# A change to a kernel

A Trainium2 kernel in Tile. Each change is traced through the code before it is run; then its result is given, and at the end why.

## The inputs

The reference program's inputs, by name, type and shape:

~~~text
x: float32 [1250, 768]
src: int32 [20000]
dst: int32 [20000]
L0_gnn_norm_g: float32 [768]
L0_gnn_norm_b: float32 [768]
L0_gnn_W1: float32 [768, 768]
L0_gnn_a_src1: float32 [4, 192]
L0_gnn_a_dst1: float32 [4, 192]
L0_gnn_b1: float32 [768]
L0_gnn_W2: float32 [768, 192]
L0_gnn_a_src2: float32 [2, 96]
L0_gnn_a_dst2: float32 [2, 96]
L0_gnn_b2: float32 [192]
L0_gnn_Wu: float32 [960, 768]
L0_gnn_bu: float32 [768]
L0_mix_w_qkv: float32 [768, 2304]
L0_mix_w_proj: float32 [768, 768]
L0_mix_b_proj: float32 [768]
L0_ffn_router_w: float32 [768, 8]
L0_ffn_w_gate: float32 [8, 768, 768]
L0_ffn_w_up: float32 [8, 768, 768]
L0_ffn_w_down: float32 [8, 768, 768]
L0_ffn_ws_gate: float32 [768, 384]
L0_ffn_ws_up: float32 [768, 384]
L0_ffn_ws_down: float32 [384, 768]
L0_ffn_sg_w: float32 [768, 1]
L0_ffn_sg_b: float32 [1]
~~~

## The kernel

This version passes the check below. Parts that the changes do not touch are left out, as marked.

~~~python
from contextlib import ExitStack
import concourse.bass as bass
import concourse.tile as tile
from concourse import mybir
from concourse.masks import make_identity
from concourse._compat import with_exitstack
F32 = mybir.dt.float32
F16 = mybir.dt.float16
BF16 = mybir.dt.bfloat16
I8 = mybir.dt.int8
I16 = mybir.dt.int16
I32 = mybir.dt.int32
AF = mybir.ActivationFunctionType
ALU = mybir.AluOpType
AX = mybir.AxisListType
PSUM = bass.MemoryType.PSUM
P = 128
TP = 125
NT = 10
N = TP * NT
D = 768
KD = D // P
HALF = D // 2
CHUNKS = [(0, 375), (375, 375), (750, 500)]
EPS = 1e-5
SLOPE = 0.2
H1, C1 = 4, 192
H2, C2 = 2, 96
NH, HD = 12, 64
NPAIR = NH // 2
NE, HID, HS = 8, 768, 384
ECH = 160
CB, CW = 50, 50
HT = NT
PART = 64
NPART = P // PART
NBLK = -(-((NE - 2) * NPART - 2 * (-N // PART)) // NPART)
NSURE = -(-(2 * N + NE * PART // 2) // P)
NSLOT = NBLK * P
CO = H2 * (C2 + 1) + 2 * H2
CG = CO + 2
TINY = 2.0 ** -64
def part_bcast(ap, parts, n):
    return bass.AP(tensor=ap.tensor, offset=ap.offset, ap=[[0, parts], [1, n]])
@with_exitstack
def gps_block(ctx: ExitStack, tc: tile.TileContext, x, src, dst, norm_g, norm_b, W1, a_src1, a_dst1, b1,
# ... lines 47 to 49 left out
    const = ctx.enter_context(tc.tile_pool(name="const", bufs=1, reuse_waits="tile"))
    big = ctx.enter_context(tc.tile_pool(name="big", bufs=1, reuse_waits="tile"))
    dram = ctx.enter_context(tc.tile_pool(name="slots", bufs=1, space=bass.MemoryType.DRAM))
    xd = dram.tile([N, D], F32, name="xd")
    who = dram.tile([NSLOT, 1], I32, name="who")
    ys = dram.tile([NSLOT, D], F32, name="ys")
    xd_t = xd.rearrange("(t p) d -> t p d", p=TP)
    who_b = who.rearrange("(b p) o -> b (p o)", p=P)
    who_p = who.rearrange("(b p) o -> p (b o)", p=P)
    ys_b = ys.rearrange("(b p) d -> b p d", p=P)
    acc = big.tile([TP, NT, D], F32, name="acc")
    x_t = x.rearrange("(t p) d -> p t d", p=TP)
    ident = const.tile([P, P], F32, name="ident")
    make_identity(nc, ident)
    pair_mask = const.tile([P, P], F32, name="pair_mask")
# ... lines 65 to 67 left out
    sgb = const.tile([TP, 1], F32, name="sgb")
    b1w2 = const.tile([TP, CO], F32, name="b1w2")
    ctx_g = ExitStack()
    h1pool = ExitStack()
    h1p = h1pool.enter_context(tc.tile_pool(name="h1p", bufs=1, side="right", reuse_waits="tile"))
    G = h1p.tile([TP, NT, H1, CG], F32, name="G")
    s1 = h1p.tile([TP, NT, 2, H1], F32, name="s1")
    edpool = ExitStack()
    edp = edpool.enter_context(tc.tile_pool(name="edges", bufs=1, side="right", reuse_waits="tile"))
    wg = edp.tile([P, KD, H1 * CG], F32, name="wg")
    steps16 = edp.tile([TP, 2 * CB * HT], F16, name="steps16")
    nc.gpsimd.iota(steps16, pattern=[[1, 2 * CB * HT]], base=0, channel_multiplier=0,
                   allow_small_or_imprecise_dtypes=True)
    ident16 = edp.tile([TP, TP], F16, name="ident16")
    nc.gpsimd.tensor_copy(ident16, ident[:TP, :TP])
    lo = edp.tile([TP, ECH], F32, name="lo")
    lo16 = edp.tile([TP, ECH], F16, name="lo16")
    key = edp.tile([TP, ECH], F32, name="key")
    rel = edp.tile([TP, ECH], F32, name="rel")
    bw = edp.tile([TP, 2, 2 * CG], F32, name="bw")
    bias = edp.tile([TP, 2, HALF], F32, name="bias")
    turned_ = ExitStack()
    xnp = turned_.enter_context(tc.tile_pool(name="xnp", bufs=1, reuse_waits="tile"))
    xnT = xnp.tile([P, KD, N], F32, name="xnT")
    def rsqrt(pool, ve, n, name):
        s = pool.tile([TP, 3, n], F32, name=f"{name}_rs", tag=f"rs{n}")
        r, q, y = (s[:, i, :] for i in range(3))
        nc.scalar.activation(r, ve, AF.Sqrt)
        nc.vector.reciprocal(y, r)
        nc.vector.tensor_mul(q, y, y)
        nc.vector.tensor_mul(q, q, ve)
        nc.vector.tensor_scalar(q, q, -0.5, 1.5, op0=ALU.mult, op1=ALU.add)
        nc.vector.tensor_mul(r, q, y)
        return r
    def moments(pool, srcs, name):
        n = len(srcs)
        mv = pool.tile([TP, n, 2], F32, name=f"{name}_mv", tag=f"mv{n}")
        for i, a in enumerate(srcs):
            st = pool.tile([TP, 2, 6], F32, name=f"{name}_st", tag="ln_st", bufs=4)
            for s in range(2):
                nc.vector.bn_stats(st[:, s, :], a[:, s * HALF:(s + 1) * HALF])
            nc.vector.bn_aggr(mv[:, i, :], st)
        ve = pool.tile([TP, n], F32, name=f"{name}_ve", tag=f"ve{n}")
        nc.vector.tensor_scalar(ve, mv[:, :, 1], EPS, None, op0=ALU.add)
        return mv, rsqrt(pool, ve, n, name)
    tokp = ExitStack()
    p1w_ = tokp.enter_context(tc.tile_pool(name="tokw", bufs=2, side="right", reuse_waits="tile"))
    def norm(t0):
        mv, r = moments(p1w_, [acc[:, t, :] for t in range(t0, t0 + 2)], f"ln1_{t0}")
        ve2 = p1w_.tile([TP, 2], F32, name="ve2")
        nc.vector.tensor_mul(ve2, r, r)
        nc.vector.tensor_mul(ve2, ve2, mv[:, :, 1])
        nc.vector.tensor_scalar(ve2, ve2, EPS, None, op0=ALU.add)
        return mv, r, rsqrt(p1w_, ve2, 2, f"ln2_{t0}")
    with tc.tile_pool(name="ph1", bufs=1, reuse_waits="tile") as p1, tc.tile_pool(name="ph1w", bufs=2, reuse_waits="tile") as p1w, \
            tc.tile_pool(name="ph1ps", bufs=2, space=PSUM, reuse_waits="tile") as ps:
        w2 = p1.tile([C2, 2 * H1, H2 * C2], F32, name="w2")
        nc.sync.dma_start(w2, W2.rearrange("(k p) f -> p k f", p=C2))
        w1_t = W1.rearrange("(k p) f -> p k f", p=P)
        wub = p1.tile([C2, H2, D], F32, name="wub0")
        w1s, w1d = [], []
        for k0 in range(0, KD, 2):
            w1 = p1w.tile([P, 2, D], F32, name="w1", bufs=3)
# ... lines 131 to 133 left out
        for t in range(NT):
            get = nc.gpsimd.dma_start(acc[:, t, :], x_t[:, t, :])
            if t == 0:
                tc.add_manual_dep(get.ins, w1d[1].ins.name, mybir.DependencyInfo(
                    mybir.DependencyClass.Sync, mybir.DependencyReason.DATA), reason="queue order")
        nc.sync.dma_start(wub, Wu[D:D + H2 * C2, :].rearrange("(k p) f -> p k f", p=C2))
        ends_i = p1.tile([ECH // 2, 2, 2 * TP], I32, name="ends_i")
        nc.sync.dma_start(ends_i[:, 0, :], src.rearrange("(r e) -> r e", e=2 * TP))
        nc.sync.dma_start(ends_i[:, 1, :], dst.rearrange("(r e) -> r e", e=2 * TP))
        ra = p1.tile([KD, P], F32, name="ra")
        rb = p1.tile([3 * 2 * H1 + H2, C2], F32, name="rb")
# ... lines 145 to 148 left out
        a2 = p1.tile([C2, 2, H2 * C2], F32, name="a2")
        nc.scalar.dma_start(a2[:, 0, :], part_bcast(a_src2, C2, H2 * C2))
        nc.scalar.dma_start(a2[:, 1, :], part_bcast(a_dst2, C2, H2 * C2))
        nbb = p1.tile([C2, D], F32, name="nbb")
        nc.scalar.dma_start(nbb, part_bcast(norm_b, C2, D))
        br = p1.tile([2, D], F32, name="br")
# ... lines 155 to 157 left out
        def turned(rows, n, w, name):
            pt = ps.tile([P, 4, P], F32, name=f"p_{name}", tag="tr")
            nc.tensor.transpose(pt[:w, 0, :n], rows, ident[:n, :n])
            c = p1.tile([w, n], F32, name=name)
            nc.scalar.copy(c, pt[:w, 0, :n])
            return c
        bc = turned(rb, 3 * 2 * H1 + H2, C2, "bc")
        gb = turned(ra, KD, P, "gb")
        w2x = p1.tile([C2, 2 * H1, CG], F32, name="w2x")
# ... lines 167 to 169 left out
        for j in range(2):
            o = H2 * (C2 + 1) + j * H2
            for k0 in range(0, 2 * H1, 4):
                pr = p1w.tile([C2, 4, H2, C2], F32, name="pr")
# ... lines 174 to 178 left out
        bw1 = p1.tile([C2, KD, 2 * H1], F32, name="bw1")
        for k in range(KD):
            wt = p1w.tile([C2, 2 * H1, P], F32, name="wt")
            for j0 in range(0, 2 * H1, 4):
                pt = ps.tile([P, 4, P], F32, name="p_w1", tag="tr")
# ... lines 184 to 186 left out
            wb1 = p1w.tile([C2, 2 * H1, P], F32, name="wb1", bufs=1)
            nc.vector.tensor_mul(wb1, wt, nbb[:, None, k * P:(k + 1) * P].to_broadcast([C2, 2 * H1, P]))
            nc.vector.tensor_reduce(bw1[:, k, :], wb1, axis=AX.X, op=ALU.add)
            pm = ps.tile([P, 2, 512], F32, name="p_wg", tag="mm", bufs=3)
# ... lines 191 to 197 left out
        bws = p1.tile([C2, 2 * H1], F32, name="bws")
        nc.vector.tensor_reduce(bws, bw1.rearrange("p k j -> p j k"), axis=AX.X, op=ALU.add)
        pb = ps.tile([TP, 2, 512], F32, name="pb", tag="mm", bufs=3)
# ... lines 201 to 206 left out
        ones = p1.tile([P, TP], F32, name="ones")
        nc.gpsimd.memset(ones, 1.0)
        pb2 = ps.tile([TP, 2, 512], F32, name="pb2", tag="mm", bufs=3)
# ... lines 210 to 216 left out
        pb3 = ps.tile([TP, 2, 512], F32, name="pb3", tag="mm", bufs=3)
# ... lines 218 to 224 left out
        src_f = p1.tile([TP, ECH], F32, name="src_f")
        dst_f = p1.tile([TP, ECH], F32, name="dst_f")
        ends_f = p1.tile([ECH // 2, 2, 2 * TP], F32, name="ends_f")
        nc.gpsimd.tensor_copy(ends_f, ends_i)
        for i, cols in enumerate((src_f, dst_f)):
            pe = ps.tile([P, 4, P], F32, name="pe", tag="tr")
# ... lines 231 to 234 left out
        hi = p1.tile([TP, ECH], F32, name="hi")
        nc.vector.tensor_scalar(hi, src_f, float(TP), None, op0=ALU.is_ge)
# ... lines 237 to 241 left out
        base = p1.tile([TP, ECH], F32, name="base")
        nc.gpsimd.iota(base, pattern=[[TP * HT, ECH // 16], [8 * HT, 16]], base=-22 * HT, channel_multiplier=0,
                       allow_small_or_imprecise_dtypes=True)
        nc.vector.tensor_sub(rel, key, base)
    def weights(dst_tile, w):
        nc.sync.dma_start(dst_tile, w.rearrange("(k p) f -> p k f", p=P))
    early = turned_.enter_context(tc.tile_pool(name="early", bufs=1, reuse_waits="tile"))
    gp = ctx_g.enter_context(tc.tile_pool(name="graph", bufs=1, reuse_waits="tile"))
    cntT = gp.tile([TP, NT, N], I16, name="cntT")
    absent = gp.tile([TP, NT, N], I8, name="absent")
    kv_t = w_qkv.rearrange("(k p) (j f) -> p k j f", p=P, j=3)
    wkv0 = early.tile([P, KD, 2, 2 * P], F32, name="wkv0", tag="early")
    for j in range(2):
        nc.sync.dma_start(wkv0[:, :, j, :], kv_t[:, :, j + 1, 0:2 * P])
    with tc.tile_pool(name="cnt", bufs=1, reuse_waits="tile") as cp, \
            tc.tile_pool(name="tokps", bufs=2, space=PSUM, reuse_waits="tile") as ps, \
            tc.tile_pool(name="cntps", bufs=3, space=PSUM, reuse_waits="tile") as pcp:
        zero = cp.tile([P, D], F32, name="zero")
        nc.gpsimd.memset(zero, 0.0)
        nc.sync.dma_start(who_b, zero[:NBLK, :P].bitcast(I32))
        for j in range(NSURE, NBLK):
            nc.sync.dma_start(ys_b[j], zero)
        off = cp.tile([TP, ECH], F32, name="off")
        nc.vector.tensor_scalar(off, rel, 0.0, None, op0=ALU.is_lt)
        nc.vector.scalar_tensor_tensor(off, rel, float(CW * HT), off, op0=ALU.is_ge, op1=ALU.add)
        offs = cp.tile([TP, 2], F32, name="offs")
        nc.vector.tensor_reduce(offs[:, 0:1], off, axis=AX.X, op=ALU.add)
        nc.vector.memset(offs[:, 1:2], 1.0)
        po = ps.tile([P, 4, P], F32, name="po", tag="tr")
        nc.tensor.matmul(po[0:1, 0, 0:1], offs[:, 0:1], offs[:, 1:2], start=True, stop=True)
        off_i = cp.tile([1, 1], I32, name="off_i")
        nc.vector.tensor_copy(off_i, po[0:1, 0, 0:1])
        NB = N // CB
        BC = CB * HT
        firsts = [c // 16 * TP + c % 16 * 8 - 22 for c in range(ECH)]
        reach = [range(max(f, 0) // CB, (min(f + CW, N) - 1) // CB + 1) for f in firsts]
        wide = [cp.tile([TP, 2 * BC], F16, name=f"wide{i}") for i in range(6)]
        for w in wide:
            nc.gpsimd.memset(w[:, BC:], 0.0)
        def counted(b, pc):
            nc.scalar.copy(cntT[:, :, b * CB:(b + 1) * CB], pc[:, :BC].rearrange("p (d h) -> p h d", h=HT))
            for t in range(NT):
                if b * CB < (t + 1) * TP <= (b + 1) * CB:
                    there(t)
        def there(t):
            tok = slice(t * TP, (t + 1) * TP)
            nc.vector.tensor_tensor(cntT[:, t, tok], cntT[:, t, tok], ident[:TP, :TP], ALU.add)
            c16 = c16s[t % 2]
            nc.scalar.copy(c16, cntT[:, :, tok])
            for s0 in range(0, NT, 5):
                pt = ps.tile([P, 8, P], F16, name="ptc", tag="tr")
                for i in range(5):
                    nc.tensor.transpose(pt[:TP, i, :TP], c16[:, s0 + i, :], ident16)
                nc.vector.tensor_scalar(absent[:, t, s0 * TP:(s0 + 5) * TP].rearrange("p (s q) -> p s q", s=5),
                                        pt[:TP, 0:5, :TP], 0.0, -1.0, op0=ALU.is_equal, op1=ALU.mult)
        c16s = [cp.tile([TP, NT, TP], F16, name=f"c16_{i}") for i in range(2)]
        def chunks():
            LB = 8
            open_ = {}
            for c in range(ECH):
                if c % LB == 0:
                    los = cp.tile([TP, LB, TP], F16, name="los", bufs=2)
# ... lines 304 to 307 left out
                for b in reach[c]:
                    new = b not in open_
                    if new:
                        open_[b] = pcp.tile([TP, 512], F32, name="pc")
# ... lines 312 to 320 left out
        for t0 in range(0, NT, 2):
# ... lines 322 to 325 left out
            for i, t in enumerate(ts):
                tok = slice(t * TP, (t + 1) * TP)
                xn = p1w_.tile([TP, D], F32, name="xn")
                nc.vector.tensor_scalar(xn, acc[:, t, :], mv[:, i, 0:1], r[:, i:i + 1], op0=ALU.subtract, op1=ALU.mult)
                nc.gpsimd.tensor_add(acc[:, t, :], acc[:, t, :], bias.rearrange("p s d -> p (s d)"))
                for k0 in range(0, KD, 3):
                    pt = ps.tile([P, 4, P], F32, name="pt", tag="tr")
# ... lines 333 to 335 left out
                for s in range(2):
                    ph = ps.tile([TP, 512], F32, name="ph", tag="mm", bufs=3)
# ... lines 338 to 348 left out
        lof = [cp.tile([TP, TP], F16, name=f"lof{i}") for i in range(2)]
        relg = cp.tile([TP, ECH], F32, name="relg")
        n_off = nc.values_load(off_i[0:1, 0:1], min_val=0, max_val=2 * TP * ECH)
        with tc.If(n_off > 0):
            for b0 in range(0, NB, 2):
                bs = range(b0, min(b0 + 2, NB))
                nc.vector.tensor_scalar(relg, key, float(-b0 * BC), None, op0=ALU.add)
                pcs = [pcp.tile([TP, 512], F32, name="pc") for _ in bs]
# ... lines 357 to 366 left out
    p3 = ctx_g.enter_context(tc.tile_pool(name="gat", bufs=1, reuse_waits="tile"))
    pmx = ctx_g.enter_context(tc.tile_pool(name="gatmax", bufs=2, reuse_waits="tile"))
    ps_m = ctx_g.enter_context(tc.tile_pool(name="gatps", bufs=2, space=PSUM, reuse_waits="tile"))
    W = N // 2
    NH2 = NT // 2
    SPLIT = [(0, W // 2), (W // 2, W - W // 2)]
    def rows(cols, n, name, scale=1.0):
        r = p3.tile([8, N], F32, name=name, tag="rows")
        for j, (c0, cw) in enumerate(CHUNKS):
            pt = ps_m.tile([P, 512], F32, name="m_row", tag="m")
            for i in range(cw // TP):
                nc.tensor.transpose(pt[:n, i * TP:(i + 1) * TP], cols[:, c0 // TP + i, :], ident[:TP, :TP])
            nc.scalar.activation(r[:n, c0:c0 + cw], pt[:n, :cw], AF.Copy, scale=scale)
        d = dram.tile([n, N], F32, name=f"{name}_d")
        nc.gpsimd.dma_start(d, r[:n, :])
        return d
    class Largest:
        def __init__(self, name, ss, sd, H):
            self.name, self.ss, self.sd, self.H = name, ss, sd, H
            self.srow = rows(ss, H, f"{name}_srow", TINY)
            self.mx = p3.tile([TP, NT, H], F32, name=f"{name}_mx")
        def head(self, h):
            self.ssb = pmx.tile([TP, N], F32, name="ssb")
            nc.gpsimd.dma_start(self.ssb, bass.AP(tensor=self.srow.tensor, offset=self.srow.offset + h * N,
                                                ap=[[0, TP], [1, N]]))
        def tile(self, h, dt):
            junk = pmx.tile([TP, N], BF16, name="junk", bufs=1)
            nc.vector.tensor_tensor_reduce(out=junk, in0=self.ssb, in1=absent[:, dt, :], scale=1.0,
                                           scalar=-3.0e38, op0=ALU.add, op1=ALU.max,
                                           accum_out=self.mx[:, dt, h:h + 1])
        def columns(self):
            name, H, ss, sd = self.name, self.H, self.ss, self.sd
            z = p3.tile([TP, NT, H], F32, name=f"{name}_z")
            nc.vector.scalar_tensor_tensor(z, self.mx, 1.0 / TINY, sd, op0=ALU.mult, op1=ALU.add)
            em = p3.tile([TP, NT, H], F32, name=f"{name}_em")
            nc.vector.scalar_tensor_tensor(em, z, SLOPE, z, op0=ALU.mult, op1=ALU.max)
            rc = p3.tile([TP, NT, 2 * H], F32, name=f"{name}_rc")
            nc.vector.tensor_sub(rc[:, :, 0:H], sd, em)
            nc.vector.scalar_tensor_tensor(rc[:, :, H:2 * H], sd, SLOPE, em, op0=ALU.mult, op1=ALU.subtract)
            ss02 = p3.tile([TP, NT, H], F32, name=f"{name}_ss02")
            nc.vector.tensor_scalar(ss02, ss, SLOPE, None, op0=ALU.mult)
            return ss02, rows(rc, 2 * H, f"{name}_rrow")
    with tc.tile_pool(name="ph2", bufs=1, reuse_waits="tile") as p2:
        first = Largest("g1", s1[:, :, 0, :], s1[:, :, 1, :], H1)
        wp = p2.tile([P, KD, D], F32, name="wp")
        weights(wp, w_proj)
        kvb = p2.tile([P, NPAIR, 2, P], F32, name="kvb")
        def elu1(pool, dst_tile, ps_in, shape, tag):
            e = pool.tile(shape, F32, name=f"e_{tag}", tag=f"e_{tag}{shape[1]}")
            nc.scalar.activation(e, ps_in, AF.Exp)
            r = pool.tile(shape, F32, name=f"r_{tag}", tag=f"r_{tag}{shape[1]}")
            nc.scalar.activation(r, ps_in, AF.Relu)
            nc.vector.scalar_tensor_tensor(dst_tile, e, 1.0, r, op0=ALU.min, op1=ALU.add)
        with tc.tile_pool(name="kvw", bufs=2, side="right", reuse_waits="tile") as p2w, tc.tile_pool(name="kvps", bufs=2, space=PSUM, reuse_waits="tile") as ps:
            vss = [p2w.tile([TP, 2, P + 1], F32, name=f"vs{i}", bufs=1) for i in range(3)]
# ... lines 422 to 424 left out
            for pr in range(0, NPAIR, 2):
                wkv = wkv0
                if pr > 0:
                    wkv = (p2w if pr == 2 else early).tile([P, KD, 2, 2 * P], F32, name=f"wkv{pr}", bufs=1,
# ... lines 429 to 431 left out
                pkv = [ps.tile([P, P + 1], F32, name=f"pkv{i}", bufs=1) for i in range(2)]
                for t in range(NT):
                    tok = slice(t * TP, (t + 1) * TP)
                    pp = ps.tile([TP, 2, 2 * P], F32, name="pp", bufs=3)
                    for k in range(KD):
                        nc.tensor.matmul(pp, xnT[:, k, tok], wkv[:, k, :, :], start=(k == 0), stop=(k == KD - 1))
                    ks = p2w.tile([TP, 2 * P], F32, name="ks")
# ... lines 439 to 443 left out
                    for h, dt in todo[:2]:
                        if dt == 0:
                            first.head(h)
                        first.tile(h, dt)
                    del todo[:2]
                for i in range(2):
                    kvs = p2w.tile([P, P + 1], F32, name="kvs")
# ... lines 451 to 454 left out
        with tc.tile_pool(name="qw", bufs=2, reuse_waits="tile") as p2w, tc.tile_pool(name="qps", bufs=2, space=PSUM, reuse_waits="tile") as ps:
            for t0, qt in ((0, 4), (4, 4), (8, 2)):
                qw = qt * TP
                tok = slice(t0 * TP, t0 * TP + qw)
                at = early.tile([P, KD, 2, 2 * P], F32, name="at", tag="early").rearrange("p k j f -> p k (j f)")
                for pr in range(NPAIR):
                    wq = p2w.tile([P, KD, P], F32, name="wq")
                    nc.sync.dma_start(wq, w_qkv[:, pr * P:(pr + 1) * P].rearrange("(k p) f -> p k f", p=P))
                    pq = ps.tile([P, 512], F32, name="pq")
                    for k in range(KD):
                        nc.tensor.matmul(pq[:, :qw], wq[:, k, :], xnT[:, k, tok], start=(k == 0), stop=(k == KD - 1))
                    qs = p2w.tile([P, 4 * TP], F32, name="qs")
                    elu1(p2w, qs[:, :qw], pq[:, :qw], [P, qw], "q")
                    pn = [ps.tile([P, 512], F32, name=f"pn{j}", bufs=1) for j in range(2)]
                    for j in (1, 0):
                        nc.tensor.matmul(pn[j][:, :qw], kvb[:, pr, j, :], qs[:, :qw], start=True, stop=True)
                    z = p2w.tile([P, 4 * TP], F32, name="z", bufs=1)
                    nc.vector.reciprocal(z[:, :qw], pn[1][:, :qw])
                    nc.vector.tensor_mul(at[:, pr, :qw], pn[0][:, :qw], z[:, :qw])
                for i in range(qt):
                    pu = ps.tile([TP, 2, 512], F32, name="pu2", bufs=1)
# ... lines 476 to 481 left out
    def attend(pw, ss, ss02, rrow, H, begin, step, finish, fill=lambda half: None):
        for half in range(2):
            for h in range(H):
                r = pmx.tile([TP, 2, W], F32, name="r", tag="ssb")
# ... lines 486 to 488 left out
                for st in range(NT):
                    ea = pw.tile([TP, W], F32, name="ea", bufs=2)
                    nc.scalar.activation(ea, r[:, 0, :], AF.Exp, bias=ss[:, st, h:h + 1])
                    eb = pw.tile([TP, W], F32, name="eb", bufs=2)
                    nc.scalar.activation(eb, r[:, 1, :], AF.Exp, bias=ss02[:, st, h:h + 1])
                    nc.vector.tensor_max(ea, ea, eb)
                    u = pw.tile([TP, W], F32, name="u", bufs=3)
# ... lines 496 to 500 left out
    wu0 = early.tile([P, KD, 2, 2 * P], F32, name="wu0", tag="early").rearrange("p k j f -> p k (j f)")[:, :, :HALF]
    wu_t = Wu[0:D, :].rearrange("(k p) f -> p k f", p=P)
    nc.sync.dma_start(wu0, wu_t[:, :, :HALF])
    with tc.tile_pool(name="h2p", bufs=1, reuse_waits="tile") as hp, tc.tile_pool(name="gatw", bufs=2, reuse_waits="tile") as pw:
        h2 = hp.tile([TP, NT, CO], F32, name="h2")
        with tc.tile_pool(name="g1ps", bufs=NH2, space=PSUM, reuse_waits="tile") as ps_a:
            def step1(pa, st, h, u):
                for i in range(NH2):
                    nc.tensor.matmul(pa[i][:, :CO + 1], u[:, i * TP:(i + 1) * TP], G[:, st, h, :CO + 1],
                                     start=(st == 0), stop=(st == NT - 1))
            def finish1(pa, half, h):
                for i in range(NH2):
                    t = half * NH2 + i
                    rd = pw.tile([TP, 1], F32, name="rd")
                    nc.vector.reciprocal(rd, pa[i][:, CO:CO + 1])
                    nc.vector.scalar_tensor_tensor(h2[:, t, :], pa[i][:, :CO], rd, b1w2 if h == 0 else h2[:, t, :],
                                                   op0=ALU.mult, op1=ALU.add)
            attend(pw, s1[:, :, 0, :], ss02, rrow, H1,
                   lambda: [ps_a.tile([TP, 512], F32, name="pa") for _ in range(NH2)], step1, finish1)
        h1pool.close()
        fp = ctx.enter_context(tc.tile_pool(name="ffn", bufs=1, side="right", reuse_waits="tile"))
        g2 = fp.tile([TP, NT, 2], F32, name="g2")
        al = fp.tile([TP, NT], F32, name="al")
        slot = fp.tile([TP, 2, NT], I32, name="slot")
        blk = fp.tile([TP, NBLK + 1], I32, name="blk")
        place = fp.tile([TP, NBLK, NPART], I32, name="place")
        ids = fp.tile([P, NBLK], I32, name="ids")
        lg = fp.tile([TP, NT, NE + 1], F32, name="lg")
        rw = fp.tile([P, KD, NE + 1], F32, name="rw")
        nc.scalar.dma_start(rw[:, :, 0:NE], router_w.rearrange("(k p) e -> p k e", p=P))
        nc.scalar.dma_start(rw[:, :, NE:NE + 1], sg_w.rearrange("(k p) e -> p k e", p=P))
        def normed(ts, pw, ps):
            n = len(ts)
            mv = pw.tile([TP, n, 2], F32, name=f"ln3_mv{ts[0]}", bufs=1)
            for i, t in enumerate(ts):
                st = pw.tile([TP, 2, 6], F32, name="ln3_st", bufs=2)
                for s in range(2):
                    nc.vector.bn_stats(st[:, s, :], acc[:, t, s * HALF:(s + 1) * HALF])
                nc.vector.bn_aggr(mv[:, i, :], st)
                yield
            ve = pw.tile([TP, n], F32, name=f"ln3_ve{ts[0]}", bufs=1)
            nc.vector.tensor_scalar(ve, mv[:, :, 1], EPS, None, op0=ALU.add)
            r = rsqrt(pw, ve, n, f"ln3_{ts[0]}")
            yield
            for i, t in enumerate(ts):
                xf = pw.tile([TP, D], F32, name="xf", tag="xf", bufs=2)
                nc.vector.tensor_scalar(xf, acc[:, t, :], mv[:, i, 0:1], r[:, i:i + 1], op0=ALU.subtract, op1=ALU.mult)
                nc.gpsimd.dma_start(xd_t[t], xf)
                for k0 in range(0, KD, 3):
                    pt = ps.tile([P, 512], F32, name="ptf", tag="m")
                    pk = pt.rearrange("p (k q) -> p k q", q=P)
                    for k in range(3):
                        nc.tensor.transpose(pk[:, k, :TP], xf[:, (k0 + k) * P:(k0 + k + 1) * P], ident[:TP, :TP])
                    nc.scalar.copy(xnT[:, k0:k0 + 3, t * TP:(t + 1) * TP], pk[:, 0:3, :TP])
                yield
        def routes(groups, pw, ps):
            pl = ps.tile([P, 512], F32, name="pl", tag="m")
# ... lines 558 to 563 left out
            lr = pw.tile([TP, D], F32, name="lr", tag="xf", bufs=2)[:NE + 1, :6 * TP].rearrange("p (q c) -> p q c", q=2)
            for q, ts in enumerate(groups):
                nc.scalar.copy(lr[:, q, :len(ts) * TP], pl[32 * q:32 * q + NE + 1, :len(ts) * TP])
            pt = ps.tile([P, 512], F32, name="plt", tag="m")
# ... lines 568 to 577 left out
        with tc.tile_pool(name="wup", bufs=1, side="right", reuse_waits="tile") as wp2, \
                tc.tile_pool(name="lnp", bufs=1, side="right", reuse_waits="tile") as lnp, \
                tc.tile_pool(name="wups", bufs=2, space=PSUM, reuse_waits="tile") as ps_u, \
                tc.tile_pool(name="g2ps", bufs=1, space=PSUM, reuse_waits="tile") as ps_a, \
                tc.tile_pool(name="g2ps2", bufs=2, space=PSUM, reuse_waits="tile") as ps_f:
            wus = [wu0, wp2.tile([P, KD, HALF], F32, name="wu1")]
            nc.sync.dma_start(wus[1], wu_t[:, :, HALF:])
            wub = wp2.tile([C2 + 1, H2, D + 1], F32, name="wub")
# ... lines 586 to 590 left out
            def update():
                for t, s in [(t, s) for ts in halves for s in range(2) for t in ts]:
                    pu = ps_u.tile([TP, 512], F32, name="pu")
                    for k in range(KD):
                        nc.tensor.matmul(pu[:, :HALF], xnT[:, k, t * TP:(t + 1) * TP], wus[s][:, k, :],
                                         start=(k == 0), stop=(k == KD - 1))
                        if k % 2:
                            yield
                    av = acc[:, t, s * HALF:(s + 1) * HALF]
                    nc.vector.tensor_add(av, pu[:, :HALF], av)
            parts = update()
            def some(n):
                for _ in range(n):
                    next(parts, None)
            def step2(pa, st, h, u):
                for i, (c0, cw) in enumerate(SPLIT):
                    nc.tensor.matmul(pa[:C2 + 1, i, :cw], h2[:, st, h * (C2 + 1):(h + 1) * (C2 + 1)],
                                     u[:, c0:c0 + cw], start=(st == 0), stop=(st == NT - 1))
            def finish2(pa, half, h):
                numT = pw.tile([C2 + 1, W], F32, name="numT")
                for i, (c0, cw) in enumerate(SPLIT):
                    nc.scalar.copy(numT[:, c0:c0 + cw], pa[:C2 + 1, i, :cw])
                for i in range(NH2):
                    t = half * NH2 + i
                    rd = pw.tile([TP, 1], F32, name="rd")
                    for s, w in ((1, HALF + 1), (0, HALF)):
                        pm = ps_f.tile([P, 512], F32, name="pm")
# ... lines 618 to 625 left out
            for h in range(H2):
                second.head(h)
                for t in range(NT):
                    second.tile(h, t)
# ... lines 630 to 633 left out
            def ahead():
                ts = halves[0]
                yield from normed(ts, lnp, ps_m)
                yield from routes((ts[:3], ts[3:]), lnp, ps_m)
            others = ahead()
            count = iter(range(NT * H2 * 2))
            def fill(half):
                if half == 1:
                    next(others, None)
                some(1 if half == 1 else next(count) % 2)
            attend(pw, second.ss, ss02, rrow, H2, lambda: ps_a.tile([P, 2, 512], F32, name="pn2"), step2, finish2,
# ... lines 645 to 648 left out
            wsg = [early.tile([P, KD, 2, 2 * P], F32, name="wsg", tag="early").rearrange("p k j f -> p (k j f)")[
# ... lines 650 to 652 left out
    nh = HS // P
    xpool = ctx.enter_context(tc.tile_pool(name="xpool", bufs=1, side="right", reuse_waits="tile"))
    hTs_s = xpool.tile([P, nh, N], F32, name="hTs_s")
    wsd = xpool.tile([P, nh, D], F32, name="wsd")
    wa = ctx.enter_context(tc.tile_pool(name="wa", bufs=1, side="right", reuse_waits="tile"))
    rings = [wa.tile([P, 2, KD, D], F32, name=f"w{n}") for n in "gu"]
    sh = ExitStack()
    shp = sh.enter_context(tc.tile_pool(name="shared", bufs=1, reuse_waits="tile"))
    wsg.append(shp.tile([P, KD, HS], F32, name="wsu"))
    nc.sync.dma_start(wsg[1], ws_up.rearrange("(k p) f -> p k f", p=P))
    nc.sync.dma_start(wsd, ws_down.rearrange("(k p) f -> p k f", p=P))
    sact = sh.enter_context(tc.tile_pool(name="sact", bufs=2, reuse_waits="tile"))
    sps = sh.enter_context(tc.tile_pool(name="sps", bufs=2, space=PSUM, reuse_waits="tile"))
    with tc.tile_pool(name="fln", bufs=2, reuse_waits="tile") as pw, tc.tile_pool(name="flnps", bufs=2, space=PSUM, reuse_waits="tile") as ps:
        tri = pw.tile([TP, 2, TP], F32, name="tri", bufs=1)
# ... lines 668 to 670 left out
        steps = pw.tile([TP, NE, -(-N // PART)], F32, name="steps", bufs=1)
        nc.gpsimd.iota(steps, pattern=[[0, NE], [PART, -(-N // PART)]], base=0, channel_multiplier=0,
                       allow_small_or_imprecise_dtypes=True)
        jb = pw.tile([TP, NBLK * NPART, NE], F32, name="jb", bufs=1)
        nc.gpsimd.iota(jb, pattern=[[1, NBLK * NPART], [0, NE]], base=0, channel_multiplier=0,
                       allow_small_or_imprecise_dtypes=True)
        odd = pw.tile([TP, -(-NBLK // 2), 2], F32, name="odd", bufs=1)
        nc.gpsimd.iota(odd, pattern=[[0, -(-NBLK // 2)], [1, 2]], base=0, channel_multiplier=0,
                       allow_small_or_imprecise_dtypes=True)
        rev = pw.tile([TP, NT, NE], F32, name="rev", bufs=1)
        nc.gpsimd.iota(rev, pattern=[[0, NT], [-1, NE]], base=NE, channel_multiplier=0,
                       allow_small_or_imprecise_dtypes=True)
        number = pw.tile([TP, NT], I32, name="number", bufs=1)
        nc.gpsimd.iota(number, pattern=[[TP, NT]], base=0, channel_multiplier=1)
# ... lines 685 to 690 left out
        mx = pw.tile([TP, NT], F32, name="r_mx", bufs=1)
        nc.vector.tensor_reduce(mx, lg[:, :, 0:NE], axis=AX.X, op=ALU.max)
        pb = pw.tile(S3, F32, name="r_p", bufs=1)
        nc.vector.tensor_sub(pb, lg[:, :, 0:NE], mx[:, :, None].to_broadcast(S3))
        nc.scalar.activation(pb, pb, AF.Exp)
        nc.vector.tensor_reduce(mx, pb, axis=AX.X, op=ALU.add)
# ... lines 697 to 699 left out
        for r in range(2):
            m = pw.tile([TP, NT], F32, name=f"r_m{r}", bufs=1)
            nc.vector.tensor_reduce(m, pb, axis=AX.X, op=ALU.max)
            o = pw.tile(S3, F32, name=f"r_o{r}", bufs=1)
            nc.vector.tensor_tensor(o, pb, m[:, :, None].to_broadcast(S3), ALU.is_equal)
            nc.vector.tensor_mul(o, o, rev)
            f = pw.tile([TP, NT], F32, name=f"r_f{r}", bufs=1)
# ... lines 707 to 712 left out
        both = pw.tile(S3, F32, name="both", bufs=1)
        nc.vector.tensor_add(both, hot[0], hot[1])
        pc = ps.tile([P, 512], F32, name="pc", tag="m")[:TP, :2 * NT * NE].rearrange("p (i t e) -> p i t e", i=2, e=NE)
        for i in range(2):
            nc.tensor.matmul(pc[:, i], tri[:, i, :], both, start=True, stop=True)
        seen = pw.tile([TP, NT + 1, NE], F32, name="seen", bufs=1)
# ... lines 719 to 721 left out
        cmp = pw.tile([TP, NE, -(-N // PART)], F32, name="cmp", bufs=1)
        nc.vector.tensor_tensor(cmp, seen[:, NT, :, None].to_broadcast([TP, NE, -(-N // PART)]), steps, ALU.is_gt)
        nb = pw.tile([TP, NE], F32, name="nb", bufs=1)
        nc.vector.tensor_reduce(nb, cmp, axis=AX.X, op=ALU.add)
        nc.vector.tensor_scalar(nb, nb, float(NPART), None, op0=ALU.max)
        sb = pw.tile([TP, NE + 1], F32, name="sb", bufs=1)
# ... lines 728 to 730 left out
        first = pw.tile(S3, F32, name="first", bufs=1)
# ... lines 732 to 734 left out
        at = pw.tile([TP, 2, NT], F32, name="at", bufs=1)
        for r in range(2):
            pick = pw.tile(S3, F32, name="pick")
# ... lines 738 to 741 left out
        for t in range(NT):
            for r in range(2):
                put = nc.gpsimd.indirect_dma_start(
                    out=who, out_offset=bass.IndirectOffsetOnAxis(ap=slot[:, r, t:t + 1], axis=0),
                    in_=number[:, t:t + 1], in_offset=None, bounds_check=NSLOT - 1, oob_is_err=False)
                for p in puts:
# ... lines 748 to 750 left out
        for p in puts:
            tc.add_manual_dep(get.ins, p.ins.name, mybir.DependencyInfo(
                mybir.DependencyClass.Sync, mybir.DependencyReason.DATA), reason="all slots")
        ends = pw.tile([TP, NBLK * NPART, NE], F32, name="ends", bufs=1)
        nc.vector.tensor_tensor(ends, jb, sb[:, None, 1:NE + 1].to_broadcast([TP, NBLK * NPART, NE]), ALU.is_ge)
        pe = pw.tile([TP, NBLK, NPART], F32, name="pe", bufs=1)
        nc.vector.tensor_reduce(pe, ends.rearrange("p (b i) e -> p b i e", i=NPART), axis=AX.X, op=ALU.add)
        nc.vector.tensor_scalar(pe, pe, float(NE - 1), None, op0=ALU.min)
        be = pw.tile([TP, NBLK + 1], F32, name="be", bufs=1)
# ... lines 760 to 766 left out
        den = pw.tile([TP, NT], F32, name="r_den", bufs=1)
# ... lines 768 to 770 left out
        rest = pw.tile([TP, NT], F32, name="rest", bufs=1)
# ... lines 772 to 775 left out
        for c0, cw in CHUNKS:
            for f in range(nh):
                pg = sps.tile([P, 512], F32, name="pg")
                pu = sps.tile([P, 512], F32, name="pu3")
# ... lines 780 to 783 left out
                sg = sact.tile([P, 512], F32, name="sgs")
# ... lines 785 to 790 left out
    wb = blocks.enter_context(tc.tile_pool(name="wb", bufs=1, reuse_waits="tile"))
    fw = blocks.enter_context(tc.tile_pool(name="fw", bufs=1, reuse_waits="tile"))
    with tc.tile_pool(name="fps", bufs=1, space=PSUM, reuse_waits="tile") as ps:
        n_part = nc.values_load(blk[0:1, NBLK:NBLK + 1], min_val=0, max_val=NBLK * NPART)
        two = range(2)
        rings.append(wb.tile([P, 2, KD, D], F32, name="wd"))
        xin = [xpool.tile([P, D], F32, name=f"xin{i}") for i in two]
        xTs = [fw.tile([P, KD, P], F32, name=f"xT{i}") for i in two]
        hs = [fw.tile([P, D], F32, name=f"h{i}") for i in two]
        hTs = [fw.tile([P, KD, P], F32, name=f"hT{i}") for i in two]
        yo = [fw.tile([P, D], F32, name=f"y{i}") for i in two]
        ptr = [ps.tile([P, 3, P], F32, name=f"ptr{i}") for i in two]
        pgs = [ps.tile([P, 512], F32, name=f"pgb{i}") for i in two]
        pus = [ps.tile([P, 512], F32, name=f"pub{i}") for i in two]
        pd = ps.tile([P, 2, 512], F32, name="pdb")
        experts, spots = {}, {}
        def gather(j):
            if j < NBLK:
                nc.gpsimd.indirect_dma_start(
                    out=xin[j % 2], out_offset=None, in_=xd,
                    in_offset=bass.IndirectOffsetOnAxis(ap=ids[:, j:j + 1], axis=0),
                    bounds_check=N - 1, oob_is_err=False)
        def fetch(j, i):
            if j >= NBLK:
                return
            if i == 0:
                experts[j] = nc.sync.value_load(blk[0:1, j:j + 1], min_val=0, max_val=NE - 1)
            w = (w_gate, w_up, w_down)[i]
            nc.sync.dma_start(rings[i][:, j % 2], w[bass.ds(experts[j], 1)].rearrange("o (k p) f -> p (o k) f", p=P))
        def places(j):
            at = [j % 2] * NPART
            if j > 0:
                for i in range(NPART - 1):
                    at[i] = nc.tensor.value_load(place[0:1, j, i:i + 1], min_val=0, max_val=1)
            spots[j] = at
        def product(j, i, pt, rows, s):
            for k in range(KD):
                for q, at in enumerate(spots[j]):
                    part = slice(q * PART, (q + 1) * PART)
                    w = rings[i][:, at] if isinstance(at, int) else rings[i][:, bass.ds(at, 1)].rearrange(
                        "p o k f -> p (o k) f")
                    nc.tensor.matmul(pt[part, :HALF], rows[:, k, part], w[:, k, s * HALF:(s + 1) * HALF],
                                     start=(k == 0), stop=(k == KD - 1))
        def turned(dst, src):
            for i in two:
                for k in range(3):
                    nc.tensor.transpose(ptr[i][:, k, :], src[:, (3 * i + k) * P:(3 * i + k + 1) * P], ident)
                nc.scalar.copy(dst[:, 3 * i:3 * i + 3, :], ptr[i])
        def rows(j):
            turned(xTs[j % 2], xin[j % 2])
        def hidden(j):
            turned(hTs[j % 2], hs[j % 2])
        def gate(j, s):
            h = hs[j % 2][:, s * HALF:(s + 1) * HALF]
            product(j, 0, pgs[s], xTs[j % 2], s)
            nc.scalar.activation(h, pgs[s][:, :HALF], AF.Sigmoid)
            nc.vector.tensor_mul(h, h, pgs[s][:, :HALF])
        def up(j, s):
            h = hs[j % 2][:, s * HALF:(s + 1) * HALF]
            product(j, 1, pus[s], xTs[j % 2], s)
            nc.vector.tensor_mul(h, h, pus[s][:, :HALF])
        def down(j):
            y = yo[j % 2]
            for s in two:
                product(j, 2, pd[:, s], hTs[j % 2], s)
            nc.vector.tensor_copy(y.rearrange("p (s d) -> p s d", s=2), pd[:, :, :HALF])
            nc.scalar.dma_start(ys_b[j], y)
        for j in two:
            gather(j)
            for i in range(2):
                fetch(j, i)
            if j == 0:
                fetch(j, 2)
        places(0)
        rows(0)
        for j in range(NSURE):
            gate(j, 0)
# ... lines 868 to 870 left out
            if j > 0 and j + 1 < NSURE + 1:
                fetch(j + 1, 0)
            if j + 1 < NSURE:
                places(j + 1)
            for s in two:
                up(j, s)
            if j > 0 and j + 1 < NSURE + 1:
                fetch(j + 1, 1)
            gather(j + 2) if j + 2 < NSURE + 1 else None
            if j + 1 < NSURE:
                rows(j + 1)
            if j > 0:
                down(j - 1)
                fetch(j, 2)
        hidden(NSURE - 1)
        down(NSURE - 1)
        fetch(NSURE, 2)
        with ExitStack() as deeper:
            for j in range(NSURE, NBLK):
                deeper.enter_context(tc.If(n_part > j * NPART))
                gather(j + 1)
# ... lines 892 to 895 left out
                fetch(j + 1, 0)
                for s in two:
                    up(j, s)
                fetch(j + 1, 1)
                hidden(j)
                down(j)
                fetch(j + 1, 2)
    blocks.close()
    out_t = out.rearrange("(t p) d -> p t d", p=TP)
    with tc.tile_pool(name="comb", bufs=1, reuse_waits="tile") as cb, tc.tile_pool(name="cps", bufs=3, space=PSUM, reuse_waits="tile") as ps:
        ygs = [cb.tile([TP, D], F32, name=f"yg{i}") for i in range(2 * NT)]
        for t in range(NT):
            for r in range(2):
                nc.gpsimd.indirect_dma_start(
                    out=ygs[2 * t + r], out_offset=None, in_=ys,
                    in_offset=bass.IndirectOffsetOnAxis(ap=slot[:, r, t:t + 1], axis=0),
                    bounds_check=NSLOT - 1, oob_is_err=False)
        for t in range(NT):
            pd = ps.tile([TP, 2, 512], F32, name="pds")
            for s in range(2):
                for f in range(nh):
                    nc.tensor.matmul(pd[:, s, :HALF], hTs_s[:, f, t * TP:(t + 1) * TP],
                                     wsd[:, f, s * HALF:(s + 1) * HALF], start=(f == 0), stop=(f == nh - 1))
            av = acc[:, t, :].rearrange("p (s d) -> p s d", s=2)
            nc.vector.scalar_tensor_tensor(av, pd[:, :, :HALF], al[:, t:t + 1], av, op0=ALU.mult, op1=ALU.add)
            for r in range(2):
                nc.vector.scalar_tensor_tensor(acc[:, t, :], ygs[2 * t + r], g2[:, t, r:r + 1], acc[:, t, :],
                                               op0=ALU.mult, op1=ALU.add)
            nc.sync.dma_start(out_t[:TP - 5, t, :], acc[:TP - 5, t, :])
            nc.scalar.dma_start(out_t[TP - 5:, t, :], acc[TP - 5:, t, :])
_G, _M, _F = "L0_gnn_", "L0_mix_", "L0_ffn_"
_INS = ["x", "src", "dst"] + [_G + n for n in (
# ... lines 928 to 930 left out
def kernel(**inputs):
# ... lines 932 to 937 left out
    for name in _INS:
        a = _np.ascontiguousarray(inputs[name])
        arrays[f"in_{name}_dram"] = a
        args.append(nc.dram_tensor(f"in_{name}_dram", a.shape, mybir.dt.from_np(a.dtype), kind="ExternalInput").ap())
    args.append(nc.dram_tensor("out_0_dram", (N, D), F32, kind="ExternalOutput").ap())
# ... lines 943 to 947 left out
~~~

## The check

Each version is built for the chip and then run in the instruction-level simulator with its race detector on. The run must end, and the outputs must be finite and agree with the reference within bounds. A version can fail by a data race, a semaphore race, a deadlock, NaN or inf, wrong values, a read of memory that it has not written, or a refusal by the build. The simulator fills memory that was never written with NaN and refuses most reads of bytes that still belong to an earlier tile. Tile gives a tile its slot at its first write; tiles of one tag take their slots in the order in which the code first writes them, while other ready work may be reordered; a deadlock over slots is found when the kernel is built. The race detector takes semaphore waits and drains, with what follows from them, as order. Queue order serves between TensorE's matmuls and transposes, except in the row-tile case below; on another engine it does not order a compute instruction's write after an earlier compute instruction's read, whatever the distance. It also counts as data races, when nothing orders them, two engines on one PSUM bank and 32-partition quadrant, reads included; two matmuls from different row tiles of one tiling mode into one bank and quadrant; and two Pool instructions in which different Q7 cores both read or both write the same 16 partitions, the cores being counted from each operand's start partition. A wait on an engine's compute instruction covers its earlier compute instructions. Most reads of SBUF or PSUM bytes last written under another tensor's name are refused, padding included.

## Change 1, to the kernel above

~~~diff
--- before.py
+++ after.py
@@ -51,12 +51,11 @@
     big = ctx.enter_context(tc.tile_pool(name="big", bufs=1, reuse_waits="tile"))
     dram = ctx.enter_context(tc.tile_pool(name="slots", bufs=1, space=bass.MemoryType.DRAM))
     xd = dram.tile([N, D], F32, name="xd")
-    who = dram.tile([NSLOT, 1], I32, name="who")
-    ys = dram.tile([NSLOT, D], F32, name="ys")
+    who = dram.tile([NSLOT, 2], I32, name="who")
+    ys = dram.tile([2 * N + P - TP, D], F32, name="ys")
     xd_t = xd.rearrange("(t p) d -> t p d", p=TP)
     who_b = who.rearrange("(b p) o -> b (p o)", p=P)
-    who_p = who.rearrange("(b p) o -> p (b o)", p=P)
-    ys_b = ys.rearrange("(b p) d -> b p d", p=P)
+    who_p = who.rearrange("(b p) o -> p b o", p=P)
     acc = big.tile([TP, NT, D], F32, name="acc")
     x_t = x.rearrange("(t p) d -> p t d", p=TP)
     ident = const.tile([P, P], F32, name="ident")
@@ -256,11 +255,9 @@
     with tc.tile_pool(name="cnt", bufs=1, reuse_waits="tile") as cp, \
             tc.tile_pool(name="tokps", bufs=2, space=PSUM, reuse_waits="tile") as ps, \
             tc.tile_pool(name="cntps", bufs=3, space=PSUM, reuse_waits="tile") as pcp:
-        zero = cp.tile([P, D], F32, name="zero")
-        nc.gpsimd.memset(zero, 0.0)
-        nc.sync.dma_start(who_b, zero[:NBLK, :P].bitcast(I32))
-        for j in range(NSURE, NBLK):
-            nc.sync.dma_start(ys_b[j], zero)
+        nobody = cp.tile([NBLK, P, 2], I32, name="nobody")
+        nc.gpsimd.iota(nobody, pattern=[[0, P], [2 * N, 2]], base=0, channel_multiplier=0)
+        nc.sync.dma_start(who_b, nobody.rearrange("b p o -> b (p o)"))
         off = cp.tile([TP, ECH], F32, name="off")
         nc.vector.tensor_scalar(off, rel, 0.0, None, op0=ALU.is_lt)
         nc.vector.scalar_tensor_tensor(off, rel, float(CW * HT), off, op0=ALU.is_ge, op1=ALU.add)
@@ -524,7 +521,7 @@
         slot = fp.tile([TP, 2, NT], I32, name="slot")
         blk = fp.tile([TP, NBLK + 1], I32, name="blk")
         place = fp.tile([TP, NBLK, NPART], I32, name="place")
-        ids = fp.tile([P, NBLK], I32, name="ids")
+        ids = fp.tile([P, NBLK, 2], I32, name="ids")
         lg = fp.tile([TP, NT, NE + 1], F32, name="lg")
         rw = fp.tile([P, KD, NE + 1], F32, name="rw")
         nc.scalar.dma_start(rw[:, :, 0:NE], router_w.rearrange("(k p) e -> p k e", p=P))
@@ -680,8 +677,9 @@
         rev = pw.tile([TP, NT, NE], F32, name="rev", bufs=1)
         nc.gpsimd.iota(rev, pattern=[[0, NT], [-1, NE]], base=NE, channel_multiplier=0,
                        allow_small_or_imprecise_dtypes=True)
-        number = pw.tile([TP, NT], I32, name="number", bufs=1)
-        nc.gpsimd.iota(number, pattern=[[TP, NT]], base=0, channel_multiplier=1)
+        number = pw.tile([TP, 2, NT, 2], I32, name="number", bufs=1)
+        for r in range(2):
+            nc.gpsimd.iota(number[:, r], pattern=[[TP, NT], [r * N, 2]], base=0, channel_multiplier=1)
         for ts in (range(NH2, NH2 + 3), range(NH2 + 3, NT)):
             for _ in normed(ts, pw, ps):
                 pass
@@ -743,7 +741,7 @@
             for r in range(2):
                 put = nc.gpsimd.indirect_dma_start(
                     out=who, out_offset=bass.IndirectOffsetOnAxis(ap=slot[:, r, t:t + 1], axis=0),
-                    in_=number[:, t:t + 1], in_offset=None, bounds_check=NSLOT - 1, oob_is_err=False)
+                    in_=number[:, r, t, :], in_offset=None, bounds_check=NSLOT - 1, oob_is_err=False)
                 for p in puts:
                     tc.declare_no_dep(put.ins, p.ins, reason="slots differ")
                 puts.append(put)
@@ -805,14 +803,11 @@
         pd = ps.tile([P, 2, 512], F32, name="pdb")
         experts, spots = {}, {}
         def gather(j):
-            if j < NBLK:
-                nc.gpsimd.indirect_dma_start(
-                    out=xin[j % 2], out_offset=None, in_=xd,
-                    in_offset=bass.IndirectOffsetOnAxis(ap=ids[:, j:j + 1], axis=0),
-                    bounds_check=N - 1, oob_is_err=False)
+            nc.gpsimd.indirect_dma_start(
+                out=xin[j % 2], out_offset=None, in_=xd,
+                in_offset=bass.IndirectOffsetOnAxis(ap=ids[:, j, 0:1], axis=0),
+                bounds_check=N - 1, oob_is_err=False)
         def fetch(j, i):
-            if j >= NBLK:
-                return
             if i == 0:
                 experts[j] = nc.sync.value_load(blk[0:1, j:j + 1], min_val=0, max_val=NE - 1)
             w = (w_gate, w_up, w_down)[i]
@@ -854,75 +849,89 @@
             for s in two:
                 product(j, 2, pd[:, s], hTs[j % 2], s)
             nc.vector.tensor_copy(y.rearrange("p (s d) -> p s d", s=2), pd[:, :, :HALF])
-            nc.scalar.dma_start(ys_b[j], y)
+            nc.gpsimd.indirect_dma_start(
+                out=ys, out_offset=bass.IndirectOffsetOnAxis(ap=ids[:, j, 1:2], axis=0),
+                in_=y, in_offset=None, bounds_check=2 * N - 1, oob_is_err=False)
+        def shared(t, banks):
+            for s, pt in enumerate(banks):
+                half = slice(s * HALF, (s + 1) * HALF)
+                for f in range(nh):
+                    nc.tensor.matmul(pt[:TP, :HALF], hTs_s[:, f, t * TP:(t + 1) * TP], wsd[:, f, half],
+                                     start=(f == 0), stop=(f == nh - 1))
+                nc.vector.scalar_tensor_tensor(acc[:, t, half], pt[:TP, :HALF], al[:, t:t + 1], acc[:, t, half],
+                                               op0=ALU.mult, op1=ALU.add)
         for j in two:
             gather(j)
             for i in range(2):
                 fetch(j, i)
-            if j == 0:
-                fetch(j, 2)
+        fetch(0, 2)
         places(0)
         rows(0)
         for j in range(NSURE):
+            more = j + 1 < NSURE
             gate(j, 0)
             if j > 0:
                 hidden(j - 1)
             gate(j, 1)
-            if j > 0 and j + 1 < NSURE + 1:
+            if j > 0 and more:
                 fetch(j + 1, 0)
-            if j + 1 < NSURE:
+            if more:
                 places(j + 1)
             for s in two:
                 up(j, s)
-            if j > 0 and j + 1 < NSURE + 1:
+            if j > 0 and more:
                 fetch(j + 1, 1)
-            gather(j + 2) if j + 2 < NSURE + 1 else None
-            if j + 1 < NSURE:
+            if j + 2 < NSURE:
+                gather(j + 2)
+            if more:
                 rows(j + 1)
             if j > 0:
                 down(j - 1)
                 fetch(j, 2)
         hidden(NSURE - 1)
+        shared(0, pgs)
+        shared(1, pus)
         down(NSURE - 1)
-        fetch(NSURE, 2)
         with ExitStack() as deeper:
             for j in range(NSURE, NBLK):
                 deeper.enter_context(tc.If(n_part > j * NPART))
-                gather(j + 1)
+                gather(j)
+                for i in range(3):
+                    fetch(j, i)
                 places(j)
                 rows(j)
                 for s in two:
                     gate(j, s)
-                fetch(j + 1, 0)
                 for s in two:
                     up(j, s)
-                fetch(j + 1, 1)
                 hidden(j)
                 down(j)
-                fetch(j + 1, 2)
     blocks.close()
     out_t = out.rearrange("(t p) d -> p t d", p=TP)
     with tc.tile_pool(name="comb", bufs=1, reuse_waits="tile") as cb, tc.tile_pool(name="cps", bufs=3, space=PSUM, reuse_waits="tile") as ps:
-        ygs = [cb.tile([TP, D], F32, name=f"yg{i}") for i in range(2 * NT)]
+        ygs = [cb.tile([P, 2, D], F32, name=f"yg{t}") for t in range(NT)]
         for t in range(NT):
-            for r in range(2):
-                nc.gpsimd.indirect_dma_start(
-                    out=ygs[2 * t + r], out_offset=None, in_=ys,
-                    in_offset=bass.IndirectOffsetOnAxis(ap=slot[:, r, t:t + 1], axis=0),
-                    bounds_check=NSLOT - 1, oob_is_err=False)
-        for t in range(NT):
-            pd = ps.tile([TP, 2, 512], F32, name="pds")
-            for s in range(2):
-                for f in range(nh):
-                    nc.tensor.matmul(pd[:, s, :HALF], hTs_s[:, f, t * TP:(t + 1) * TP],
-                                     wsd[:, f, s * HALF:(s + 1) * HALF], start=(f == 0), stop=(f == nh - 1))
-            av = acc[:, t, :].rearrange("p (s d) -> p s d", s=2)
-            nc.vector.scalar_tensor_tensor(av, pd[:, :, :HALF], al[:, t:t + 1], av, op0=ALU.mult, op1=ALU.add)
-            for r in range(2):
-                nc.vector.scalar_tensor_tensor(acc[:, t, :], ygs[2 * t + r], g2[:, t, r:r + 1], acc[:, t, :],
-                                               op0=ALU.mult, op1=ALU.add)
+            nc.sync.dma_start(ygs[t], bass.AP(tensor=ys.tensor, offset=ys.offset + t * TP * D,
+                                              ap=[[D, P], [N * D, 2], [1, D]]))
+        def store(t):
             nc.sync.dma_start(out_t[:TP - 5, t, :], acc[:TP - 5, t, :])
             nc.scalar.dma_start(out_t[TP - 5:, t, :], acc[TP - 5:, t, :])
+        done = []
+        for t in range(2, NT):
+            pd = ps.tile([TP, 2, 512], F32, name="pds")
+            shared(t, [pd[:, s, :] for s in range(2)])
+            if t == NT - 1:
+                store(t)
+            if t < 3:
+                continue
+            for u in range(2 * (t - 3), min(2 * (t - 3) + 2, NT)):
+                for r in range(2):
+                    nc.vector.scalar_tensor_tensor(acc[:, u, :], ygs[u][:TP, r, :], g2[:, u, r:r + 1], acc[:, u, :],
+                                                   op0=ALU.mult, op1=ALU.add)
+                if u < NT - 1:
+                    done.append(u)
+            while done and done[0] <= t:
+                store(done.pop(0))
 _G, _M, _F = "L0_gnn_", "L0_mix_", "L0_ffn_"
 _INS = ["x", "src", "dst"] + [_G + n for n in (
     "norm_g", "norm_b", "W1", "a_src1", "a_dst1", "b1", "W2", "a_src2", "a_dst2", "b2", "Wu", "bu")] + [
~~~

### Trace

1. The hunks, in order.
- DRAM tiles: `who` becomes [NSLOT, 2]; `ys` becomes [2N+P−TP, D] = [2503, 768]; `ys_b` goes; `who_p` becomes p b o.
- Pool `cnt`: `zero` and the zero fill of `ys` go; `nobody` [NBLK, P, 2] I32 is made by iota and sent to `who_b`.
- `ids` becomes [P, NBLK, 2].
- `number` becomes [TP, 2, NT, 2], with one iota per r.
- The scatter into `who` sends `number[:, r, t, :]`, two words per row.
- `gather` and `fetch` lose their NBLK guards; `gather` indexes by `ids[:, j, 0:1]`.
- `down` scatters `y` into `ys` by `ids[:, j, 1:2]` with bound 2N−1. The new `shared` uses `pgs` and `pus` for tiles 0 and 1. The prefetch across the If boundary goes.
- Pool `comb`: `ygs[t]` is [P, 2, D], loaded by a plain sync DMA; there is a new `store` and a new combine loop.

2. Constants. NPART = 2, ceil(1250/64) = 20, NBLK = ceil((12+40)/2) = 26, NSURE = ceil((2500+256)/128) = 22, NSLOT = 3328.

3. Initial and real contents of `who`. The pattern `[[0, P], [2 * N, 2]]` gives (0, 2500) per slot. `who_b` is [26, 256], and so is the rearranged `nobody`. For `number`, `[[TP, NT], [r * N, 2]]` with multiplier 1 gives (t·125+p, t·125+p+r·1250). For r=0 the second word runs 0..1249; for r=1 it runs 1250..2499. The load of `ids` from `who_p` is left out; the shapes [128, 26, 2] agree. An empty slot gathers token 0, which is finite, as before.

4. The scatter in `down`. Do real indices repeat within one DMA? Each (token, r) has its own slot and its own row, so they do not. Empty slots carry 2500, above `bounds_check=2 * N - 1`, with `oob_is_err=False`. Read as named, those rows are dropped, so the largest row written is 2499. The scatter writes the tile `ys`, and Tile tracks it like the earlier block writes. Blocks skipped by `tc.If(n_part > j * NPART)` hold no tokens, so rows 0..2499 are all written.

5. The new read of `ys`. The pattern is `ap=[[D, P], [N * D, 2], [1, D]]` from offset t·125·D, so partition p and r read row t·125 + p + r·1250, with p up to 127.
- t=0: rows 0..127 and 1250..1377.
- t=5: rows 625..752 and 1875..2002.
- t=9: rows 1125..1252 and 2375..2502.
Row 2502 is the last row of the 2503, so the read is in bounds. Who writes rows 2500, 2501 and 2502? The old writers `nc.sync.dma_start(ys_b[j], zero)` and `nc.scalar.dma_start(ys_b[j], y)` are both removed. The only remaining printed writer is the scatter of step 4, bounded at 2499. Row 2500 is the sentinel and is dropped. Even if it landed, 2501 and 2502 are named by no index. So the load of `ygs[9]` reads three DRAM rows that were never written. The consumer takes `ygs[u][:TP, r, :]`, so partitions 125..127 reach no arithmetic. The access is still a read of unwritten memory, which the check lists as a failure. If the simulator only filled those rows with NaN, they would stay in unused partitions.

6. Prefetch in the main loop.
- Prologue: gather 0 and 1, gate/up weights 0 and 1, down weights 0.
- j=0: rows(1), gather(2).
- j=1: fetch(2,0), fetch(2,1), down(0), then fetch(1,2) into slot 1.
- j=20: fetches block 21; gather(22) is not issued.
- j=21: no gate/up fetch; down(20), fetch(21,2).
`experts[j]` is set at i=0 before i=1 and i=2 use it. In the If for j=22, `fetch(22, i)` overwrites slot 0, which held block 20, while slot 1 keeps block 21 for a part whose `place` points there. Before the change, fetch(j+1) into the other slot came only after block j's use of it, so the contents seen by `product` are the same. The largest j is 25, below NBLK, so the removed guards are not needed.

7. `shared(0, pgs)` and `shared(1, pus)`. The operand `pt[:TP, :HALF]` is 384 fp32 columns in one bank, with `start=(f == 0)`. That start clears the bank's bits on four quadrants after gate and up of block 21 have closed their groups. Later `product` calls in the If start again at k=0 per 64-partition part. The VectorE instruction has one PSUM input; `al` is a pointer scalar and `acc` is in SBUF at partition 0. These are plain tile accesses that Tile orders against the Sigmoid and `tensor_mul` readers. In `comb`, `pd[:, s, :]` is [125, 512], one bank per s, and three buffers take six banks. The ten `ygs` tiles take 10 × 6144 bytes per partition, the same as the twenty of 3072 before.

8. The combine loop by hand.
- t=2: shared(2), continue.
- t=3: u=0,1; done=[0,1]; both stored.
- t=4: u=2,3; both ≤ 4, stored; shared(2) and shared(3) came earlier.
- t=5: u=4,5; stored after shared(5).
- t=6: u=6,7; 6 stored, 7 held.
- t=7: shared(7); u=8,9; 8 is appended, 9 is not; 7 stored, 8 held.
- t=8: shared(8); `range(10, 10)` is empty; 8 stored.
- t=9: shared(9), `store(9)`; `range(12, 10)` is empty.
Is `store(t)` at t=9 too early? The expert terms of tile 9 were added at t=7 and the shared term just before the store, so it is complete. Each tile gets the shared term once, both expert terms once, and one store. Only the order of the additions differs for tiles 7 to 9.

9. Order of the `ys` read after the scatters. The AP is hand-built on `ys.tensor`. The passing `Largest.head` does likewise on a DRAM tile, but that alone closes nothing. The If block is scheduled as a unit that outside instructions cannot interleave with, and `comb` opens after `blocks.close()`. Whether a wait on the last scatter's completion is emitted for this AP cannot be seen in the printed lines. A race here remains possible and is not shown.

10. Weighing. Indices, prefetch, PSUM groups and the combine order all close. The one fault found on every schedule is step 5: the load of `ygs[9]` reads rows 2500..2502 of `ys`, which no printed line writes. The race of step 9 is only possible and ranks below it. The line that could still give a pass is `ygs[u][:TP, r, :]`, which keeps those rows out of the result if a DMA copy of unwritten DRAM is tolerated. The size `2 * N + P - TP` only keeps the read in bounds. The forecast is a refused read of unwritten memory, with a pass as a close alternative.

Verdict before the run: it reads memory that it has not written, or goes out of bounds (chance of passing: 45 in 100).

### Result

The version produced NaN or inf.

~~~text
NonfiniteError: ys_65 has 2304 nan elements, 1.171875%
~~~

## Trying a fix

Step 5 found it: the 2304 nan elements of `ys_65` are 3 × 768, rows 2500 to 2502, and 1.171875% of 128 × 2 × 768, the read for `ygs[9]`. Those rows need a finite write; filling them keeps the P-partition load, which narrowing would undo.

~~~diff
--- before.py
+++ after.py
@@ -259,4 +259,7 @@
         nc.gpsimd.iota(nobody, pattern=[[0, P], [2 * N, 2]], base=0, channel_multiplier=0)
         nc.sync.dma_start(who_b, nobody.rearrange("b p o -> b (p o)"))
+        spare = cp.tile([KD * (P - TP), P], F32, name="spare")
+        nc.gpsimd.memset(spare, 0.0)
+        nc.sync.dma_start(ys[2 * N:, :].rearrange("r (k p) -> (r k) p", p=P), spare)
         off = cp.tile([TP, ECH], F32, name="off")
         nc.vector.tensor_scalar(off, rel, 0.0, None, op0=ALU.is_lt)
~~~

The 18 × 128 zeros cover exactly rows 2500 to 2502, and Tile orders this write of `ys` before the later load. `spare` takes 512 bytes per partition beside the 1024 of `nobody`, less than the 3072 of the removed `zero`, so space should hold. What remains is a race or a value fault that the NaN stop hid, such as step 9's order; a pass is likelier. Chance of passing: 82 in 100.

The patched version passed the check.

The pass confirms that rows 2500 to 2502 lacked only a finite write; neither the race of step 9 nor a shortage of space showed (the patched version was not run on a chip). The patch cures the fault for the check. It adds one memset and one small DMA, and gives up no part of the change: the load still spans P partitions. By the code it changes no output, since partitions 125..127 of `ygs[9]` feed no arithmetic; the zeros serve the check.

## Why change 1 failed

The deciding rule comes from the message: NaN in the float32 region that a plain DMA load reads stops the run, even where no arithmetic uses it. Before the change every row of `ys` was written, by `down` for blocks 0 to NSURE-1 and by the zero fill for the rest, and the final gathers fetched only TP rows each, chosen by `slot`.

By the code a chip would not be harmed (not run): the read is in bounds, and `ygs[u][:TP, r, :]` leaves partitions 125..127 unused.

On a chip. Only the checker objects to this; by the code and the pages no harm to the result on a chip follows (not run).

The trace in hindsight. Step 5 decided it, and its row numbers hold. Step 10 expected "a refused read of unwritten memory"; the report came as a NonfiniteError on the NaN fill, so unused partitions did not save the run.

Step 4 took index 2500 to be dropped, reading the arguments as named; three full NaN rows bear it out in the simulator. Steps 3 and 4 rested on left-out lines (the `ids` load, the slot layout), and the pass agrees with them. Step 9's possible race concerns a read that the patched version keeps unchanged, and the detector did not object there.

To carry over. When a load is widened past the rows that it uses and a DRAM tile is padded to keep it in bounds, compute the rows read on the last trip and find a writer for each padding row. The simulator objects to NaN in the rows read even when no instruction consumes them.
